# Last head group projected with duplicated rather than zero-padded channels, half-width packing of the last key and prompt projections, and an earlier vector-engine transpose of batch 1 in the prologue

A Trainium2 kernel in Tile, reviewed for correctness before it was run.

## The reference

~~~python
import numpy as np
import jax
import jax.numpy as jnp
def _softmax(x, axis=-1):
    return jax.nn.softmax(x, axis=axis)
def _gelu(x):
    return jax.nn.gelu(x, approximate=True)
def _silu(x):
    return jax.nn.silu(x)
def _sigmoid(x):
    return jax.nn.sigmoid(x)
def _layernorm(x, axis=-1, eps=1e-05):
    m = jnp.mean(x, axis=axis, keepdims=True)
    v = jnp.var(x, axis=axis, keepdims=True)
    return (x - m) / jnp.sqrt(v + eps)
def _scatter_add(tgt, idx, src, axis=0):
    return tgt.at[idx].add(src)
def _segment_sum(src, seg, n):
    return jax.ops.segment_sum(src, seg, n)
kernel_name = 'mk_xattn_seq_d1_seqx_r4_088bf2'
def setup_inputs(seed: int=0):
    np.random.seed(seed)
    _w = jnp.asarray
    def _rec_inputs():
        import jax
        import jax.numpy as jnp
        _rk = jax.random.key(seed)
        x = -0.000719 + 1.001 * jax.random.normal(jax.random.fold_in(_rk, 1), (8, 112, 320), jnp.float32)
        _lenS = 112 - jax.random.randint(jax.random.fold_in(_rk, 7), (8,), 0, max(1, 112 // 4) + 1, jnp.int32)
        _lenS2 = 375 - jax.random.randint(jax.random.fold_in(_rk, 8), (8,), 0, max(1, 375 // 4) + 1, jnp.int32)
        _ctx_2048P = jax.random.normal(jax.random.fold_in(_rk, 11), (8, 16, 512), jnp.float32)
        _ctx_2048c = jax.random.dirichlet(jax.random.fold_in(_rk, 511), 0.3 * jnp.ones((16,), jnp.float32), (8, 375))
        _ctx_2048t = jnp.einsum('bsk,bkd->bsd', _ctx_2048c, _ctx_2048P)
        _ctx_2048t = _ctx_2048t * jax.lax.rsqrt(jnp.mean(jnp.square(_ctx_2048t)) + 1e-12) * 0.953939
        ctx_2048 = 0.00257118 + 0.99863 * (_ctx_2048t + 0.3 * jax.random.normal(jax.random.fold_in(_rk, 611), (8, 375, 512), jnp.float32))
        fside_S_0 = jax.random.uniform(jax.random.fold_in(_rk, 12), (112,), jnp.float32, 0.0, 0.999706)
        return (x, ctx_2048, fside_S_0)
    x, ctx_2048, fside_S_0 = _rec_inputs()
    def _L0_xattn_setup():
        import jax, jax.numpy as jnp
        import numpy as np
        HEADS = 20
        NUM_TOKENS = 4
        IP_SCALE = 1.0
        SEM_SCALE = 0.5
        RESCALE = 1.0
        EPS = 1e-12
        def _l2norm(x, axis=-1):
            n = jnp.sqrt(jnp.sum(x * x, axis=axis, keepdims=True))
            return x / jnp.maximum(n, EPS)
        key = jax.random.key(seed)
        ks = jax.random.split(key, 10)
        B, S, C = (2, 256, 320)
        T, E = (81, 512)
        inp = {'hidden_states': jax.random.normal(ks[0], (B, S, C), jnp.float32), 'encoder_hidden_states': jax.random.normal(ks[1], (B, T, E), jnp.float32), 'spatial_mask': jax.random.uniform(ks[2], (S,), jnp.float32), 'W_q': jax.random.normal(ks[3], (C, C), jnp.float32) * C ** (-0.5), 'W_k': jax.random.normal(ks[4], (E, C), jnp.float32) * E ** (-0.5), 'W_v': jax.random.normal(ks[5], (E, C), jnp.float32) * E ** (-0.5), 'W_k_ip': jax.random.normal(ks[6], (E, C), jnp.float32) * E ** (-0.5), 'W_v_ip': jax.random.normal(ks[7], (E, C), jnp.float32) * E ** (-0.5), 'W_out': jax.random.normal(ks[8], (C, C), jnp.float32) * C ** (-0.5), 'b_out': jnp.zeros((C,), jnp.float32)}
        return inp
    _L0_xattn_all = _L0_xattn_setup()
    _L0_xattn_in = {k: v for k, v in _L0_xattn_all.items() if k in ('W_q', 'W_k', 'W_v', 'W_k_ip', 'W_v_ip', 'W_out', 'b_out')}
    del _L0_xattn_all
    return {'x': x, 'ctx_2048': ctx_2048, 'fside_S_0': fside_S_0, 'L0_xattn_W_q': _L0_xattn_in['W_q'], 'L0_xattn_W_k': _L0_xattn_in['W_k'], 'L0_xattn_W_v': _L0_xattn_in['W_v'], 'L0_xattn_W_k_ip': _L0_xattn_in['W_k_ip'], 'L0_xattn_W_v_ip': _L0_xattn_in['W_v_ip'], 'L0_xattn_W_out': _L0_xattn_in['W_out'], 'L0_xattn_b_out': _L0_xattn_in['b_out']}
def reference(x, ctx_2048, fside_S_0, L0_xattn_W_q, L0_xattn_W_k, L0_xattn_W_v, L0_xattn_W_k_ip, L0_xattn_W_v_ip, L0_xattn_W_out, L0_xattn_b_out):
    import jax
    import jax.numpy as jnp
    def _L0_xattn_ref(hidden_states, encoder_hidden_states, spatial_mask, W_q, W_k, W_v, W_k_ip, W_v_ip, W_out, b_out):
        import jax, jax.numpy as jnp
        import numpy as np
        HEADS = 20
        NUM_TOKENS = 4
        IP_SCALE = 1.0
        SEM_SCALE = 0.5
        RESCALE = 1.0
        EPS = 1e-12
        def _l2norm(x, axis=-1):
            n = jnp.sqrt(jnp.sum(x * x, axis=axis, keepdims=True))
            return x / jnp.maximum(n, EPS)
        B, S, C = hidden_states.shape
        H = HEADS
        Dh = C // H
        attn_scale = Dh ** (-0.5)
        residual = hidden_states
        text_ehs = encoder_hidden_states[:, :-NUM_TOKENS]
        ip_ehs = encoder_hidden_states[:, -NUM_TOKENS:]
        def heads(x):
            return x.reshape(B, -1, H, Dh).transpose(0, 2, 1, 3)
        q = heads(hidden_states @ W_q)
        k_t = heads(text_ehs @ W_k)
        v_t = heads(text_ehs @ W_v)
        scores_t = jnp.einsum('bhsd,bhtd->bhst', q, k_t) * attn_scale
        probs_t = jax.nn.softmax(scores_t, axis=-1)
        text_out = jnp.einsum('bhst,bhtd->bhsd', probs_t, v_t)
        text_out = text_out.transpose(0, 2, 1, 3).reshape(B, S, C)
        k_ip = heads(ip_ehs @ W_k_ip)
        v_ip = heads(ip_ehs @ W_v_ip)
        attn_scores = jnp.einsum('bhsd,bhnd->bhsn', q, k_ip) * attn_scale
        qsem = jnp.einsum('bhst,bte->bhse', probs_t, text_ehs)
        qsem = _l2norm(qsem)
        ip_n = _l2norm(ip_ehs)
        sem = jnp.einsum('bhse,bne->bhsn', qsem, ip_n)
        sem = jax.lax.stop_gradient(sem)
        fused = attn_scores + SEM_SCALE * sem
        probs_ip = jax.nn.softmax(fused, axis=-1)
        probs_ip = probs_ip * spatial_mask[None, None, :, None]
        ip_out = jnp.einsum('bhsn,bhnd->bhsd', probs_ip, v_ip)
        ip_out = ip_out.transpose(0, 2, 1, 3).reshape(B, S, C)
        out = text_out + IP_SCALE * ip_out
        out = out @ W_out + b_out
        out = out + residual
        return out / RESCALE
    x = _L0_xattn_ref(x, ctx_2048, fside_S_0, L0_xattn_W_q, L0_xattn_W_k, L0_xattn_W_v, L0_xattn_W_k_ip, L0_xattn_W_v_ip, L0_xattn_W_out, L0_xattn_b_out)
    return x
_drawn_inputs = setup_inputs
def setup_inputs(seed=0):
    import zlib
    import numpy as np
    out = dict(_drawn_inputs(seed))
    spreads = {'L0_xattn_b_out': (0.0, 0.1)}
    factors = {}
    for name, (base, spread) in spreads.items():
        noise = np.random.default_rng([zlib.crc32(name.encode()), seed]).standard_normal(out[name].shape)
        drawn = base * np.exp(spread * noise) if base else spread * noise
        out[name] = jnp.asarray(drawn.astype(out[name].dtype))
    for name, factor in factors.items():
        out[name] = (out[name] * factor).astype(out[name].dtype)
    return out
~~~

## The kernel before

This version passed the check below.

Parts that the change does not touch are left out, as marked.

~~~python
from contextlib import ExitStack
import concourse.bass as bass
import concourse.tile as tile
from concourse import mybir
from concourse.masks import make_identity
from concourse._compat import with_exitstack
F32 = mybir.dt.float32
AF = mybir.ActivationFunctionType
ALU = mybir.AluOpType
AX = mybir.AxisListType
HEADS = 20
NIP = 4
SEM_SCALE = 0.5
EPS = 1e-12
@with_exitstack
def kernel_body(
    ctx: ExitStack,
    tc: tile.TileContext,
    x: bass.AP,
    ehs: bass.AP,
    smask: bass.AP,
    w_q: bass.AP,
# ... lines 23 to 29 left out
):
    nc = tc.nc
    P = 128
    B, S, C = x.shape
    T, E = ehs.shape[1:]
    H = HEADS
    D = C // H
    TT = T - NIP
    NT = (T + P - 1) // P
    TP = NT * P
    NE = E // P
    HC = P // D
    NC = (C + P - 1) // P
    CP = NC * P
    FULL = C // P
    REST = C - FULL * P
    RG = 32
    HN = H * NIP
    VW = NIP + 1 + D
    UW = TT + VW
    UV = UW - D
    SCALE = D ** -0.5
    N = B * NIP
    LEAD = 2
    GROUP = 4
    NG = H // GROUP
    BLK = TP // RG
    QN = P // RG
    WC = [UW - c * P for c in range(NT)]
    GCOL = [sum(WC[:c]) for c in range(NT + 1)]
    GW = GCOL[NT]
    UCOL = QN * GW
    assert (H, D, NC, NT, P) == (20, 16, 3, 3, 128) and RG == 2 * D
    DEAL = ((0, 1, 2, 3), (3, 2, 1, 0), (0, 1, 2, 3))
    def dealt(b, c):
        return DEAL[c] if b > 0 else DEAL[0]
    groups = [[i * HC + 2 * a + r for a in range(GROUP)] for i in range(2) for r in range(2)]
    groups.append([2 * HC + a for a in range(GROUP)])
    const = ctx.enter_context(tc.tile_pool(name="const", bufs=1))
    io = ctx.enter_context(tc.tile_pool(name="io", bufs=2))
    work = ctx.enter_context(tc.tile_pool(name="work", bufs=2))
    small = ctx.enter_context(tc.tile_pool(name="small", bufs=3))
    dram = ctx.enter_context(tc.tile_pool(name="dram", bufs=2, space=bass.MemoryType.DRAM))
    ps_qd = ctx.enter_context(tc.tile_pool(name="ps_qd", bufs=4, space=bass.MemoryType.PSUM))
    ps_sc = ctx.enter_context(tc.tile_pool(name="ps_sc", bufs=2, space=bass.MemoryType.PSUM))
    ps_mm = ctx.enter_context(tc.tile_pool(name="ps_mm", bufs=2, space=bass.MemoryType.PSUM))
    turn = []
    pools = {"mm": ps_mm, "sc": ps_sc, "qd": ps_qd}
    def bank(name, spare=False):
        tag = turn.pop(0) if turn else "sc" if spare else "mm"
        return pools[tag].tile([P, 512], F32, tag=tag, name=name)
    engines = {mybir.EngineType.PE, mybir.EngineType.SP, mybir.EngineType.DVE}
    ctx.enter_context(tc.manual_schedule(engines=engines))
    prologue = ctx.enter_context(ExitStack())
    prologue.enter_context(tc.manual_schedule())
    x_sb = const.tile([S, B, C], F32, tag="x_sb", name="x_sb")
    wq_sb = const.tile([P, NC, CP], F32, tag="wq_sb", name="wq_sb")
    wk_sb = const.tile([P, NE, CP], F32, tag="wk_sb", name="wk_sb")
    wv_sb = const.tile([P, NE, C + REST], F32, tag="wv_sb", name="wv_sb")
    wip = work.tile([P, UCOL], F32, tag="u", name="wip")
    wkip_sb = wip[:, : NE * C].rearrange("p (e f) -> p e f", f=C)
    wvip_sb = wip[:, NE * C : 2 * NE * C].rearrange("p (e f) -> p e f", f=C)
    wo_sb = const.tile([P, NC, C], F32, tag="wo_sb", name="wo_sb")
    ip_sb = const.tile([N, E], F32, tag="ip_sb", name="ip_sb")
    sm_sb = const.tile([S, 1], F32, tag="sm_sb", name="sm_sb")
    bias_sb = const.tile([S, C], F32, tag="bias_sb", name="bias_sb")
    def load_channels(eng, t, w):
        eng.dma_start(t[:, :FULL, :C], w[: FULL * P, :].rearrange("(i p) f -> p i f", p=P))
        eng.dma_start(t[:REST, FULL, :C], w[FULL * P :, :])
    def load_embed(eng, t, w):
        eng.dma_start(t[:, :, :C], w.rearrange("(p e) f -> p e f", e=NE))
    def spread(eng, t):
        v = t[:, :, FULL * P :].rearrange("p k (a r d) -> p k a r d", r=2, d=D)
        for a in (3, 2, 1):
            eng.tensor_copy(v[:, :, a, 0, :], v[:, :, a // 2, a % 2, :])
        eng.memset(v[:, :, :, 1, :], 0.0)
    def chunk(t, e):
        return t.rearrange("t (p e) -> t e p", e=NE)[:, e, :]
    def load_ctx(b):
        ct = io.tile([P, NT, E], F32, tag="ct", name=f"ct_{b}")
        if b >= LEAD:
            v = ct.rearrange("p c e -> p (c e)").rearrange("p (j f) -> p j f", f=P)
            full = TT // RG
            nc.gpsimd.memset(v[:, full, :], 0.0)
            for a in range(QN):
                nc.sync.dma_start(
                    v[a * RG : (a + 1) * RG, :full, :],
                    ehs[b, : full * RG, a * P : (a + 1) * P].rearrange("(j i) f -> i j f", i=RG),
                )
            for a in range(QN):
                nc.sync.dma_start(
                    v[a * RG : a * RG + TT - full * RG, full, :],
                    ehs[b, full * RG : TT, a * P : (a + 1) * P],
                )
            return v
        for c in range(NT):
            rows = min(P, T - c * P)
            some = rows - rows % 16
            nc.sync.dma_start(ct[:some, c, :], ehs[b, c * P : c * P + some, :])
            if some < rows:
                nc.sync.dma_start(ct[some:rows, c, :], ehs[b, c * P + some : c * P + rows, :])
        return ct
    loaded = {0: load_ctx(0)}
    nc.scalar.dma_start(ip_sb, ehs[:, TT:, :])
    wv_in = work.tile([P, BLK, P], F32, tag="xgT", name="wv_in")
# ... lines 135 to 140 left out
    ident = const.tile([P, P], F32, tag="ident", name="ident")
    make_identity(nc, ident)
    nc.gpsimd.memset(wq_sb[REST:, FULL, :], 0.0)
    half = const.tile([P, 2, P], F32, tag="half", name="half")
# ... lines 145 to 149 left out
    hmask = const.tile([P, HC], F32, tag="hmask", name="hmask")
# ... lines 151 to 154 left out
    emask = const.tile([P, 2], F32, tag="emask", name="emask")
# ... lines 156 to 158 left out
    ug = const.tile([P, GCOL[NT]], F32, tag="ug", name="ug")
    for c in range(NT):
        nc.gpsimd.memset(ug[:, GCOL[c + 1] - D - 1 : GCOL[c + 1] - D], 1.0)
        nc.gpsimd.memset(ug[:, GCOL[c + 1] - D : GCOL[c + 1]], 0.0)
    NX = 2
    x_ring = []
    for i in range(NX):
        xt = const.tile([P, QN, TP], F32, tag=f"xg_{i}", name=f"xg_{i}")
        nc.gpsimd.memset(xt, 0.0)
        x_ring.append(xt)
    attn_ring = []
    for i in range(2):
        attn_ring.append(const.tile([S, CP], F32, tag=f"attn_{i}", name=f"attn_{i}"))
    k3 = const.tile([P, NT, GROUP, 2, D], F32, tag="k3", name="k3")
    def more_constants():
        halves(1)
        nc.gpsimd.memset(k3[:, :, :, 1, :], 0.0)
        nc.gpsimd.memset(wo_sb[REST:, FULL, :], 0.0)
        for at in attn_ring:
            nc.gpsimd.memset(at[:, C:], 0.0)
    ipT = const.tile([P, NE, N], F32, tag="ipT", name="ipT")
    ipnT = const.tile([P, NE, N], F32, tag="ipnT", name="ipnT")
    kip = const.tile([P, NC, N], F32, tag="kip", name="kip")
    kipb = const.tile([P, NC, HC, NIP], F32, tag="kipb", name="kipb")
    vipd = dram.tile([N, C], F32, tag="vipd", name="vipd", bufs=1)
    vipx = dram.tile([H, NIP, C], F32, tag="vipx", name="vipx", bufs=1)
    def order_values():
        wv_by = wv_sb[:, :, :C].rearrange("p e (a g d) -> p e a g d", g=NG, d=D)
        for i in range(FULL):
            nc.vector.tensor_copy(
                wv_by[:, :, :, 2 * i : 2 * i + 2, :],
                wv_in[:, :, i * P : (i + 1) * P].rearrange("p e (a r d) -> p e a r d", r=2, d=D),
            )
        nc.vector.tensor_copy(
            wv_by[:, :, :, 2 * FULL, :],
            wv_in[:, :, FULL * P :].rearrange("p e (a d) -> p e a d", d=D),
        )
    def normalised_prompts():
        sq = work.tile([N, E], F32, tag="ipn", name="ipsq", bufs=1)
        ss = small.tile([N, 1], F32, tag="ipss", name="ipss", bufs=1)
# ... lines 199 to 203 left out
        rn = small.tile([N, 1], F32, tag="iprn", name="iprn", bufs=1)
        nc.scalar.activation(rn, ss, AF.Sqrt)
        nc.vector.reciprocal(rn, rn)
        ipn = work.tile([N, E], F32, tag="ipn", name="ipn", bufs=1)
        nc.vector.tensor_scalar(ipn, ip_sb, rn, 0.5, op0=ALU.mult, op1=ALU.mult)
        yield
        for src, dst, n in ((ipn, ipnT, "n"), (ip_sb, ipT, "r")):
            ps = bank(f"ps_ipT{n}")
            for e in range(NE):
                nc.tensor.transpose(
                    ps[:, e * N : (e + 1) * N], chunk(src, e), ident[:N, :N]
                )
            nc.vector.tensor_copy(
                dst, ps[:, : NE * N].rearrange("p (e n) -> p e n", n=N)
            )
        yield
    def prompt_projections():
        ps = bank("ps_kv")
        for e in range(NE):
            for i, w in enumerate((wkip_sb, wvip_sb)):
                nc.tensor.matmul(
                    ps[i * N : (i + 1) * N, :C],
                    ipT[:, e, :],
                    w[:, e, :],
                    start=(e == 0),
                    stop=(e == NE - 1),
                )
        kv = work.tile([2 * N, C], F32, tag="vip", name="kv", bufs=1)
        nc.scalar.copy(kv, ps[: 2 * N, :C])
        k3p = k3[:N, 0]
        nc.gpsimd.tensor_copy(
            k3p[:, :, 0, :], kv[:N, FULL * P :].rearrange("n (a d) -> n a d", d=D)
        )
        yield
        ps = bank("ps_kipT")
        for i in range(NC):
            nc.tensor.transpose(
                ps[:, i * N : (i + 1) * N],
                kv[:N, i * P : (i + 1) * P] if i < FULL else k3p.rearrange("n a r d -> n (a r d)"),
                ident[:N, :N],
            )
        nc.scalar.copy(kip, ps[:, : NC * N].rearrange("p (i n) -> p i n", n=N))
        for i in range(NC):
            nc.vector.tensor_tensor(
                kipb[:, i],
                kip[:, i, :NIP].unsqueeze(1).to_broadcast([P, HC, NIP]),
                hmask.unsqueeze(2).to_broadcast([P, HC, NIP]),
                ALU.mult,
            )
        yield
        nc.sync.dma_start(vipd, kv[N:])
        yield
    queries = {}
    pairs = [[0]] + [list(range(b, min(b + 2, B))) for b in range(1, B, 2)]
    def project_queries(bs):
        n = len(bs)
        xT = work.tile([P, NC, 2 * S], F32, tag="xT", name=f"xT_{bs[0]}", bufs=1)
        qm = work.tile([P, NC, 2, 2 * S], F32, tag="qm", name=f"qm_{bs[0]}", bufs=2)
        qT = const.tile([P, NC, S], F32, tag="qT", name="qT") if bs[0] == 0 else None
        for j, b in enumerate(bs):
            queries[b] = (qT, qm, j)
        nc.gpsimd.memset(xT[REST:, FULL, :], 0.0)
        for i in range(NC):
            cn = min(P, C - i * P)
            if bs[0] == 0:
                ps = ps_qd.tile([P, 512], F32, tag="qd", name=f"ps_x_0_{i}")
            else:
                ps = bank(f"ps_x_{bs[0]}_{i}", spare=bs[0] > 1 and i > 0)
            for j, b in enumerate(bs):
                nc.tensor.transpose(
                    ps[:cn, j * S : (j + 1) * S], x_sb[:, b, i * P : i * P + cn], ident[:S, :S]
                )
            nc.scalar.copy(xT[:cn, i, : n * S], ps[:cn, : n * S])
            yield
        for i in range(NC):
            ps = bank(f"ps_q_{bs[0]}_{i}")
            for j in range(NC):
                nc.tensor.matmul(
                    ps[:, : n * S],
                    wq_sb[:, j, i * P : (i + 1) * P],
                    xT[:, j, : n * S],
                    start=(j == 0),
                    stop=(j == NC - 1),
                )
            for r in range(2 if i < FULL else 1):
                nc.vector.tensor_scalar_mul(
                    qm[:, i, r, : n * S], ps[:, : n * S], emask[:, r : r + 1]
                )
            if qT is not None:
                nc.scalar.copy(qT[:, i, :], ps[:, :S])
            yield
    st = {}
# ... lines 296 to 298 left out
    def begin(b):
        s = st[b] = dict(ct=loaded.pop(b))
        s["ctxT"] = work.tile([P, NE, TP], F32, tag="ctxT", name=f"ctxT_{b}")
        if b < LEAD:
            nc.gpsimd.memset(s["ctxT"][:, :, T:], 0.0)
        s["kT"] = work.tile([P, NC, T], F32, tag="kT", name=f"kT_{b}")
        s["k3"] = k3
        s["vd"] = dram.tile([TP, C], F32, tag="vd", name=f"vd_{b}")
        s["u"] = work.tile([P, UCOL], F32, tag="u", name=f"u_{b}")
        s["vr"] = work.tile([P, BLK, NG, D], F32, tag="vr", name=f"vr_{b}")
        s["ipl"] = work.tile([S, H, NIP], F32, tag="ipl", name=f"ipl_{b}")
        s["ss"] = work.tile([S, H], F32, tag="ss", name=f"ss_{b}")
        s["pvs"] = work.tile([S, H, VW], F32, tag="pvs", name=f"pvs_{b}")
        s["vip"] = work.tile([S, NIP, H, D], F32, tag="vipb", name=f"vip_{b}")
    def region(b, c):
        u = st[b]["u"].rearrange("p (q w) -> p q w", w=GW)
        return u[:, :, GCOL[c] : GCOL[c + 1]]
    def prompts_behind(b):
        nc.gpsimd.tensor_copy(
            st[b]["ctxT"][:, :, TT:T], ipnT[:, :, b * NIP : (b + 1) * NIP]
        )
    def transposed_context(b):
        begin(b)
        s = st[b]
        ct, ctxT = s["ct"], s["ctxT"]
        if b >= LEAD:
            for c in range(NT):
                some = slice(c * QN, (c + 1) * QN)
                nc.vector.transpose(
                    ctxT[:, :, c * P : (c + 1) * P].rearrange("p e (j i) -> p j e i", i=RG),
                    ct[:, some, :].rearrange("p j (k e) -> p j e k", e=NE),
                )
                if c == NT - 1:
                    prompts_behind(b)
                yield
            return
        for c in range(NT):
            rows = min(P, TT - c * P)
            ps = bank(f"ps_c_{b}_{c}")
            for e in range(NE):
                nc.tensor.transpose(
                    ps[:, e * P : e * P + rows],
                    chunk(ct[:, c, :], e)[:rows],
                    ident[:rows, :rows],
                )
            o = ctxT[:, :, c * P : c * P + rows]
            i = ps.rearrange("p (e t) -> p e t", t=P)[:, :, :rows]
            if c % 2:
                nc.vector.tensor_copy(o, i)
            else:
                nc.scalar.copy(o, i)
            yield
    def awake(n, end=False):
        ps = bank(f"ps_w_{n}", spare=not end)
        for _ in range(n):
            nc.tensor.matmul(ps[:, :P], ident, ident, start=True, stop=True)
    def first_gram():
        ctxT = st[0]["ctxT"]
        banks = []
        for c in range(NT):
            banks.append(ps_qd.tile([P, 512], F32, tag="qd", name=f"ps_g_0_{c}"))
            if c == NT - 1:
                nc.gpsimd.tensor_copy(ctxT[:, :, TT:T], ipnT[:, :, :NIP])
            c0, c1 = c * P, min(c * P + P, T)
            for r in range(c + 1):
                for e in range(NE):
                    nc.tensor.matmul(
                        banks[r][:, c0 - r * P : c1 - r * P],
                        ctxT[:, e, r * P : (r + 1) * P],
                        ctxT[:, e, c0:c1],
                        start=(e == 0),
                        stop=(e == NE - 1),
                    )
                if c == NT - 1:
                    doubled(banks[r], r, 0)
                yield
    def doubled(ps, c, h):
        t0 = c * P
        k = min(P, TT - t0)
        g = ug[:, GCOL[c] : GCOL[c] + T - t0]
        nc.scalar.mul(g, ps[:, : T - t0], 2.0)
        nc.gpsimd.tensor_tensor(g[:, :k], g[:, :k], half[:, h, :k], ALU.mult)
    def gram(b):
        ctxT = st[b]["ctxT"]
        for c in range(NT):
            t0 = c * P
            ps = bank(f"ps_g_{b}_{c}")
            for e in range(NE):
                for p, q in enumerate(DEAL[c]):
                    s0 = q * RG if e > 0 else 0
                    nc.tensor.matmul(
                        ps[p * RG : (p + 1) * RG, s0 : T - t0],
                        ctxT[:, e, t0 + q * RG : t0 + (q + 1) * RG],
                        ctxT[:, e, t0 + s0 : T],
                        start=(e == 0),
                        stop=(e == NE - 1),
                    )
            doubled(ps, c, c % 2)
            yield
    def gram_to_groups(b, blocks):
        for q in blocks:
            for a in range(GROUP):
                nc.sync.dma_start(
                    st[b]["u"][a * RG : (a + 1) * RG, q * GW : (q + 1) * GW],
                    ug[q * RG : (q + 1) * RG, :],
                )
    def keys(b):
        s = st[b]
        if b > 0:
            nc.gpsimd.tensor_copy(s["kT"][:, :, TT:], kip[:, :, b * NIP : (b + 1) * NIP])
        for i in range(NC):
            ps = bank(f"ps_k_{b}_{i}", spare=0 < b < B - 1 and i == FULL)
            if 0 < b < B - 1 and i == FULL:
                for c in range(NT):
                    rows = min(P, TT - c * P)
                    nc.tensor.transpose(
                        ps[:, c * P : c * P + rows],
                        s["k3"][:rows, c].rearrange("p a r d -> p (a r d)"),
                        ident[:rows, :rows],
                    )
                nc.scalar.copy(s["kT"][:, i, :TT], ps[:, :TT])
                yield
                return
            for e in range(NE):
                nc.tensor.matmul(
                    ps[:, :TT],
                    wk_sb[:, e, i * P : (i + 1) * P],
                    s["ctxT"][:, e, :TT],
                    start=(e == 0),
                    stop=(e == NE - 1),
                )
            nc.scalar.copy(s["kT"][:, i, :TT], ps[:, :TT])
            yield
    def last_keys(b, ps):
        s = st[b]
        for e in range(NE):
            nc.tensor.matmul(
                ps[:, :TT],
                wk_sb[:, e, FULL * P :],
                s["ctxT"][:, e, :TT],
                start=(e == 0),
                stop=(e == NE - 1),
            )
        nc.scalar.copy(s["kT"][:, FULL, :TT], ps[:, :TT])
    def values(b):
        s = st[b]
        s["vext"] = work.tile([P, NT, C + REST], F32, tag="vext", name=f"vext_{b}", bufs=1)
        ctxT, vext = s["ctxT"], s["vext"]
        w = C + REST if 0 < b < B - 1 else C
        for c in range(NT):
            ps = bank(f"ps_v_{b}_{c}")
            for e in range(NE):
                nc.tensor.matmul(
                    ps[:, :w],
                    ctxT[:, e, c * P : (c + 1) * P],
                    wv_sb[:, e, :w],
                    start=(e == 0),
                    stop=(e == NE - 1),
                )
            nc.scalar.copy(vext[:, c, :w], ps[:, :w])
            if w > C and c == NT - 1:
                nc.gpsimd.tensor_copy(
                    s["k3"][:, :, :, 0, :],
                    vext[:, :, C:].rearrange("p c (a d) -> p c a d", d=D),
                )
            yield
    def values_to_dram(b, eng, c0=0, c1=NT):
        s = st[b]
        if b == 0:
            eng.dma_start(
                s["vd"][c0 * P : c1 * P].rearrange("(c p) x -> p c x", p=P),
                s["vext"][:, c0:c1, :C],
            )
            return
        for c in range(c0, c1):
            q = 0
            while q < QN:
                p, n = DEAL[c].index(q), 1
                while q + n < QN and p + n < QN and DEAL[c][p + n] == q + n:
                    n += 1
                to = c * P + p * RG
                eng.dma_start(
                    s["vd"][to : to + n * RG], s["vext"][q * RG : (q + n) * RG, c, :C]
                )
                q += n
    def values_to_groups(b, c0=0, c1=NT):
        s = st[b]
        w = NG * D
# ... lines 487 to 503 left out
    def load_prompt_values_by_head():
        t = io.tile([P, NT, E], F32, tag="ct", name="bd")
# ... lines 506 to 509 left out
    def own_channels(bd):
        nc.gpsimd.memset(bd[:, C:], 0.0)
        v = bd[:, :C].rearrange("p (h d) -> p h d", d=D)
        for sign, base in ((1, 0), (-1, NIP - 1)):
# ... lines 514 to 521 left out
            )
    def placed(b, g, chunks=range(NT)):
        s = st[b]
        for c in chunks:
# ... lines 526 to 528 left out
    def prompt_logits(b):
        s = st[b]
        qT = queries[b][0]
        ps = bank(f"ps_ip_{b}")
        for i in range(NC):
            heads = slice(0, HC, 1) if i < FULL else slice(0, HC, 2)
            hn = min(HC, H - i * HC)
            nc.tensor.matmul(
                ps[:S, i * HC * NIP : (i * HC + hn) * NIP],
                qT[:, i, :],
                kipb[:, i, heads, :],
                start=True,
                stop=True,
            )
        nc.scalar.copy(s["ipl"], ps[:S, :HN].rearrange("p (h n) -> p h n", n=NIP))
        yield
    def scores(b, g, a, early=False, ps=None):
# ... lines 546 to 548 left out
        if early and (g + a // 2) % 2:
            ps = ps_qd.tile([P, 512], F32, tag="qd", name=f"ps_s_{b}_{g}_{a}")
        elif ps is None:
            ps = ps_sc.tile([P, 512], F32, tag="sc", name=f"ps_s_{b}_{g}_{a}")
        w = T if b > 0 else TT
        nc.tensor.matmul(
            ps[:S, :w],
            qm[a * RG : (a + 1) * RG, i, r, j * S : (j + 1) * S],
            s["kT"][a * RG : (a + 1) * RG, i, :w],
            start=True,
            stop=True,
        )
        s["sc", g, a] = ps
    def probabilities(b, g, a):
        s = st[b]
        ps = s.pop(("sc", g, a))
        nmx = small.tile([S, 1], F32, tag="nmx", name=f"nmx_{b}_{g}_{a}", bufs=8)
        nc.vector.tensor_reduce(nmx, ps[:S, :TT], AX.X, ALU.max, negate=True)
        if ("p", g) not in s:
            s["p", g] = work.tile([S, GROUP, TT], F32, tag="p", name=f"p_{b}_{g}", bufs=4)
        p = s["p", g][:, a, :]
        nc.scalar.activation(p, ps[:S, :TT], AF.Exp, bias=nmx)
        if b > 0:
            nc.scalar.copy(s["ipl"][:, groups[g][a], :], ps[:S, TT:T])
        xg = x_ring[(b * NG + g) % NX]
        rows = xg[a * RG : a * RG + S // QN, :, :TT]
        eng = nc.scalar if (b, g) == (B - 1, NG - 1) and a % 2 else nc.sync
        eng.dma_start(rows, p)
    def transposed(b, g, j0=0, j1=BLK):
# ... lines 578 to 580 left out
        if ("xT", g) not in st[b]:
            st[b]["xT", g] = work.tile([P, BLK, P], F32, tag="xgT", name=f"xgT_{b}_{g}")
        xT = st[b]["xT", g]
        n = BLK // (2 if b == B - 1 or (b, g) == (0, 0) or j1 - j0 < BLK else 1)
        for j in range(j0, j1, n):
# ... lines 586 to 588 left out
            )
    def product(b, g, j, heads):
        s = st[b]
        xT = s["xT", g]
# ... lines 593 to 603 left out
    def products_in(b, g, tags):
        st[b]["qd", g] = [
            pools[tag].tile([P, 512], F32, tag=tag, name=f"ps_qd_{b}_{g}_{a}")
            for a, tag in enumerate(tags)
        ]
    def multiplied(b, g):
# ... lines 610 to 614 left out
        del st[b]["xT", g]
    def value_sums(b, g, a0=0, a1=GROUP):
        s = st[b]
        for h, ps in list(zip(groups[g], s["qd", g]))[a0:a1]:
            nc.scalar.copy(s["pvs"][:, h, :], ps[:S, TT:UW])
    def shared(b, g, n):
        s = st[b]
        some = list(enumerate(zip(groups[g], s["qd", g])))[:n]
        t = work.tile([P, NE, TP], F32, tag="ctxT", name=f"shared_{b}_{g}")
# ... lines 624 to 634 left out
        yield
    def reduced(b, g, a0=0, a1=GROUP):
        s = st[b]
        for a, (h, ps) in list(enumerate(zip(groups[g], s["qd", g])))[a0:a1]:
# ... lines 639 to 653 left out
    def finish(b):
        s = st[b]
        eng = nc.gpsimd
        def sm(name):
            return small.tile([S, H], F32, tag=name, name=f"{name}_{b}", bufs=1)
        def sm4(name):
            return small.tile([S, H, NIP], F32, tag=name, name=f"{name}_{b}", bufs=1)
# ... lines 661 to 663 left out
        if "xb" not in s:
            s["xb"] = work.tile([S, C], F32, tag="xb", name=f"xb_{b}", bufs=1)
# ... lines 666 to 702 left out
        wv = work.tile([S, NIP, H, D], F32, tag="wv", name=f"wv_{b}", bufs=1)
# ... lines 704 to 720 left out
        aT = work.tile([P, NC, S], F32, tag="aT", name=f"aT_{b}")
# ... lines 722 to 729 left out
        ob = work.tile([S, C], F32, tag="ob", name=f"ob_{b}", bufs=1)
# ... lines 731 to 735 left out
    def ending(b, bd):
# ... lines 737 to 739 left out
        def sm(name):
            return small.tile([S, H], F32, tag=name, name=f"{name}_{b}", bufs=1)
        def sm4(name):
            return small.tile([S, H, NIP], F32, tag=name, name=f"{name}_{b}", bufs=1)
# ... lines 744 to 748 left out
        attn = attn_ring[b % 2]
        def divided(on, part):
            n = part.stop - part.start
            nc.vector.reciprocal(zr[:, part], z[:, part])
# ... lines 753 to 760 left out
        aT = work.tile([P, NC, S], F32, tag="aT", name=f"aT_{b}")
# ... lines 762 to 775 left out
        for i in range(NC):
            nc.tensor.transpose(
                ps[:, i * HN : (i + 1) * HN], bd[:HN, i * P : (i + 1) * P], ident[:HN, :HN]
            )
        bT = work.tile([P, NC, 2 * S], F32, tag="xT", name="bT", bufs=1)[:, :, :HN]
        nc.scalar.copy(bT, ps[:, : NC * HN].rearrange("p (i k) -> p i k", k=HN))
        yield
        z2, rn = sm("z2"), sm("rn")
        eng.tensor_tensor(z2, z, z, ALU.mult)
        nc.vector.scalar_tensor_tensor(rn, z2, EPS * EPS, s["ss"], ALU.mult, ALU.max)
        nc.scalar.activation(rn, rn, AF.Sqrt)
        nc.scalar.preload_act_table(AF.Exp)
        divided(nc.vector, slice(h0, H))
        yield
        turned_attention(range(FULL, NC))
        ps_bw = bank("ps_bw")
        for i in range(NC):
            own = slice(i * RG, min((i + 1) * RG, HN))
            nc.tensor.matmul(
                ps_bw[own, :C], bT[:, i, own], wo_sb[:, i, :], start=True, stop=True
            )
        parts = [slice(i * C // 2, (i + 1) * C // 2) for i in range(2)]
        ps_o = [bank(f"ps_o_{b}_0", spare=True)]
        ps_o.append(ps_qd.tile([P, 512], F32, tag="qd", name=f"ps_o_{b}_1"))
        def projected(chunks):
            for ps, part in zip(ps_o, parts):
                for i in chunks:
                    nc.tensor.matmul(
                        ps[:S, part], aT[:, i, :], wo_sb[:, i, part], start=(i == 0), stop=False
                    )
        projected(range(FULL))
        nc.vector.reciprocal(rn, rn)
        fu, ex, w = sm4("fu"), sm4("ex"), sm4("w")
# ... lines 809 to 814 left out
        bw = work.tile([S, NIP, H, D], F32, tag="wv", name="bw", bufs=1)
# ... lines 816 to 824 left out
        wT = work.tile([P, NE, TP], F32, tag="ctxT", name=f"wT_{b}")[:, 0, :S]
# ... lines 826 to 830 left out
        ob = work.tile([S, C], F32, tag="xb", name=f"ob_{b}", bufs=1)
# ... lines 832 to 835 left out
        yield
    def drain(*gens):
        for gen in gens:
            for _ in gen:
                pass
    steps = [(b, g) for b in range(B) for g in range(NG)]
    gens = {}
    def run(key, make, pieces=1):
        if key not in gens:
            gens[key] = make()
# ... lines 846 to 852 left out
    next(context)
    nc.scalar.preload_act_table(AF.Exp)
    awake(3)
    next(context)
    next(products)
    next(prompts)
    next(context)
    order_values()
    drain(products)
    gram_to_groups(0, range(QN - 1))
    run(("v", 0), lambda: values(0))
    run(("q", 0), lambda: project_queries(pairs[0]), 3)
    run(("v", 0), None, 2)
    values_to_dram(0, nc.scalar)
    spread(nc.gpsimd, wq_sb)
    nc.gpsimd.tensor_copy(wv_sb[:, :, C:], wk_sb[:, :, FULL * P : C])
    spread(nc.gpsimd, wk_sb)
    run(("q", 0), None)
    run(("k", 0), lambda: keys(0))
    run(("q", 0), None)
    values_to_groups(0)
    for a in range(GROUP):
        scores(0, 0, a, early=True)
        probabilities(0, 0, a)
    gram_to_groups(0, (QN - 1,))
    run(("q", 0), None)
    turn[:] = ["mm", "qd", "qd"]
    drain(transposed_context(1))
    prompts_behind(1)
    for a in range(GROUP):
        scores(0, 1, a, early=True)
        probabilities(0, 1, a)
    load_embed(nc.sync, wkip_sb, w_k_ip)
    load_embed(nc.sync, wvip_sb, w_v_ip)
    transposed(0, 0)
    placed(0, 0)
    run(("k", 0), None, 2)
    more_constants()
    run(("g", 1), lambda: gram(1))
    prologue.close()
    ctx.enter_context(
        tc.manual_schedule(
# ... lines 895 to 897 left out
    def f(b, pieces=1):
        if b >= 0:
            run(("f", b), lambda: finish(b), pieces)
    def k(b, pieces=1):
        run(("k", b), lambda: keys(b), pieces)
    def v(b, pieces=1):
        run(("v", b), lambda: values(b), pieces)
    def gr(b, pieces=1):
        run(("g", b), lambda: gram(b), pieces)
    def q(b, pieces=1):
        for bs in pairs:
            if bs[0] == b:
                run(("q", b), lambda: project_queries(bs), pieces)
    def turned(b, pieces=1):
        if LEAD <= b < B:
            run(("c", b), lambda: transposed_context(b), pieces)
    LOW, HIGH = (0, 1), (2, 3)
    def coming_scores(n, heads, tag):
        for a in heads:
            ps = pools[tag].tile([P, 512], F32, tag=tag, name=f"ps_s_{n}_{a}")
            scores(*steps[n], a, ps=ps)
    def coming_probabilities(n, heads):
        for a in heads:
            probabilities(*steps[n], a)
# ... lines 922 to 975 left out
    def moved(b, g):
        nb = b + 1
        if b % 2 == 0:
            if g in (1, 2):
                gram_to_groups(nb, (g - 1,))
            if g == 3:
                todo = [lambda: gram_to_groups(nb, (3,)), lambda: values_to_groups(nb)]
                for move in reversed(todo) if nb == B - 1 else todo:
                    move()
        else:
            if g in (0, 1):
                gram_to_groups(nb, (g,))
            if g == 2:
                values_to_groups(nb, 0, 2)
    def behind(n):
        b, g = steps[n]
        nb = b + 1
        two = steps[n + 1 : min(n + 3, len(steps) - NG + 1)]
        def tr(i):
            if i < len(two):
                transposed(*two[i], 0, BLK // (1 + i))
        if b % 2 == 0 and g == 0:
            if n == 0:
                turn[:] = ["sc", "mm", "qd", "mm"]
                nc.sync.dma_start(x_sb[:, 1:5, :], x[1:5].rearrange("b s c -> s b c"))
            else:
                turn[:] = ["qd"] * 4 + ["mm"]
                k(b)
                f(b - 1)
                if b - 1 < B - 2:
                    prompt_values(b - 1)
            if n:
                gr(nb)
            tr(0)
            gr(nb, 2)
            if n:
                f(b - 1)
            else:
                run(("pp",), prompt_projections)
            v(nb)
            tr(1)
# ... lines 1017 to 1023 left out
        elif b % 2 == 0 and g == 2:
            turn[:] = ["qd"] * (6 + (b == 0)) + ["mm"]
            gram_to_groups(nb, (2,))
            if b == 0:
                run(("pp",), None)
            k(nb)
            q(nb, 3)
# ... lines 1031 to 1034 left out
            if b == 0:
                run(("pp",), None)
            tr(1)
            values_to_dram(nb, nc.sync)
            if b == 0:
                nc.sync.dma_start(x_sb[:, 5:, :], x[5:].rearrange("b s c -> s b c"))
        elif b % 2 == 0 and nb < B - 1:
            turn[:] = ["qd"] * (4 + (b > 0)) + ["mm", "mm"]
            turned(b + 2)
            q(nb)
            if b > 0:
                f(b - 1)
            else:
                run(("t", b), lambda: prompt_logits(b))
            k(nb)
            tr(0)
            if b > 0:
                f(b - 1)
            gr(nb + 1, 3)
            tr(1)
            if b > 0:
# ... lines 1056 to 1059 left out
        elif b % 2 == 0:
            turn[:] = ["qd"] * 4 + ["mm"]
            q(nb, 2)
            f(b - 1)
            k(nb)
            nc.scalar.preload_act_table(AF.Sqrt)
            tr(0)
            f(b - 1, 2)
            prompt_values(b)
            f(b, 2)
        elif g == 1:
            turn[:] = ["qd"] * 4 + ["mm"]
            gram_to_groups(nb, (2,))
            q(b)
            k(b)
            k(nb)
            tr(0)
            f(b - 1)
            v(nb)
            tr(1)
            v(nb)
            f(b - 1, 3)
            values_to_dram(nb, nc.sync, 0, 2)
            if b == B - 3:
                prompt_values_by_head()
        else:
            turn[:] = ["qd"] * 3 + ["sc"]
            v(nb)
            f(b - 1)
            values_to_dram(nb, nc.sync, 2)
            tr(0)
            k(nb)
# ... lines 1092 to 1117 left out
    def coming(g, heads):
        for a in heads:
            if g == 1:
                ps = ps_qd.tile([P, 512], F32, tag="qd", name=f"ps_s_{b}_{g + LEAD}_{a}")
# ... lines 1122 to 1130 left out
    for g in range(NG):
        if g == 1:
            run(("f", b - 2), None)
            last_keys(b, ps_sc.tile([P, 512], F32, tag="sc", name=f"ps_k_{b}_{FULL}"))
# ... lines 1135 to 1187 left out
_INS = [
# ... lines 1189 to 1199 left out
_OUTS = [((8, 112, 320), "float32")]
def kernel(**inputs):
# ... lines 1202 to 1208 left out
    for name in _INS:
        a = _np.ascontiguousarray(inputs[name])
        arrays[f"in_{name}_dram"] = a
        args.append(
            nc.dram_tensor(
# ... lines 1214 to 1216 left out
    for i, (shape, dtype) in enumerate(_OUTS):
        dt = _mybir.dt.from_np(_np.dtype(dtype))
        args.append(nc.dram_tensor(f"out_{i}_dram", shape, dt, kind="ExternalOutput").ap())
# ... lines 1220 to 1225 left out
~~~

## The change

The four heads of the last channel chunk no longer get zero-spread weights. Their query weights, keys and prompt keys are duplicated into the upper 64 partitions, the even/odd mask picks the head, and the group order becomes 16, 18, 17, 19. The last key projection then needs only 64 weight columns, so two token halves share one PSUM bank, and the prompt projections are packed the same way into four 32-row strips. Batch 1 now uses the 32×32 vector transpose like later batches. Its Gram product finishes in the prologue, and several loads move to the GpSimd queue.

~~~diff
--- before.py
+++ after.py
@@ -44,8 +44,9 @@
     FULL = C // P
     REST = C - FULL * P
     RG = 32
     HN = H * NIP
+    KH = (TT + 1) // 2
     VW = NIP + 1 + D
     UW = TT + VW
     UV = UW - D
     SCALE = D ** -0.5
@@ -63,9 +64,9 @@
     DEAL = ((0, 1, 2, 3), (3, 2, 1, 0), (0, 1, 2, 3))
     def dealt(b, c):
         return DEAL[c] if b > 0 else DEAL[0]
     groups = [[i * HC + 2 * a + r for a in range(GROUP)] for i in range(2) for r in range(2)]
-    groups.append([2 * HC + a for a in range(GROUP)])
+    groups.append([2 * HC + 2 * (a % 2) + a // 2 for a in range(GROUP)])
     const = ctx.enter_context(tc.tile_pool(name="const", bufs=1))
     io = ctx.enter_context(tc.tile_pool(name="io", bufs=2))
     work = ctx.enter_context(tc.tile_pool(name="work", bufs=2))
     small = ctx.enter_context(tc.tile_pool(name="small", bufs=3))
@@ -83,10 +84,10 @@
     prologue = ctx.enter_context(ExitStack())
     prologue.enter_context(tc.manual_schedule())
     x_sb = const.tile([S, B, C], F32, tag="x_sb", name="x_sb")
     wq_sb = const.tile([P, NC, CP], F32, tag="wq_sb", name="wq_sb")
-    wk_sb = const.tile([P, NE, CP], F32, tag="wk_sb", name="wk_sb")
-    wv_sb = const.tile([P, NE, C + REST], F32, tag="wv_sb", name="wv_sb")
+    wk_sb = const.tile([P, NE, C], F32, tag="wk_sb", name="wk_sb")
+    wv_sb = const.tile([P, NE, C], F32, tag="wv_sb", name="wv_sb")
     wip = work.tile([P, UCOL], F32, tag="u", name="wip")
     wkip_sb = wip[:, : NE * C].rearrange("p (e f) -> p e f", f=C)
     wvip_sb = wip[:, NE * C : 2 * NE * C].rearrange("p (e f) -> p e f", f=C)
     wo_sb = const.tile([P, NC, C], F32, tag="wo_sb", name="wo_sb")
@@ -97,18 +98,13 @@
         eng.dma_start(t[:, :FULL, :C], w[: FULL * P, :].rearrange("(i p) f -> p i f", p=P))
         eng.dma_start(t[:REST, FULL, :C], w[FULL * P :, :])
     def load_embed(eng, t, w):
         eng.dma_start(t[:, :, :C], w.rearrange("(p e) f -> p e f", e=NE))
-    def spread(eng, t):
-        v = t[:, :, FULL * P :].rearrange("p k (a r d) -> p k a r d", r=2, d=D)
-        for a in (3, 2, 1):
-            eng.tensor_copy(v[:, :, a, 0, :], v[:, :, a // 2, a % 2, :])
-        eng.memset(v[:, :, :, 1, :], 0.0)
     def chunk(t, e):
         return t.rearrange("t (p e) -> t e p", e=NE)[:, e, :]
     def load_ctx(b):
         ct = io.tile([P, NT, E], F32, tag="ct", name=f"ct_{b}")
-        if b >= LEAD:
+        if b > 0:
             v = ct.rearrange("p c e -> p (c e)").rearrange("p (j f) -> p j f", f=P)
             full = TT // RG
             nc.gpsimd.memset(v[:, full, :], 0.0)
             for a in range(QN):
@@ -168,12 +164,10 @@
         x_ring.append(xt)
     attn_ring = []
     for i in range(2):
         attn_ring.append(const.tile([S, CP], F32, tag=f"attn_{i}", name=f"attn_{i}"))
-    k3 = const.tile([P, NT, GROUP, 2, D], F32, tag="k3", name="k3")
     def more_constants():
         halves(1)
-        nc.gpsimd.memset(k3[:, :, :, 1, :], 0.0)
         nc.gpsimd.memset(wo_sb[REST:, FULL, :], 0.0)
         for at in attn_ring:
             nc.gpsimd.memset(at[:, C:], 0.0)
     ipT = const.tile([P, NE, N], F32, tag="ipT", name="ipT")
@@ -188,12 +182,12 @@
             nc.vector.tensor_copy(
                 wv_by[:, :, :, 2 * i : 2 * i + 2, :],
                 wv_in[:, :, i * P : (i + 1) * P].rearrange("p e (a r d) -> p e a r d", r=2, d=D),
             )
-        nc.vector.tensor_copy(
-            wv_by[:, :, :, 2 * FULL, :],
-            wv_in[:, :, FULL * P :].rearrange("p e (a d) -> p e a d", d=D),
-        )
+        last = wv_in[:, :, FULL * P :].rearrange("p e (u v d) -> p e u v d", v=2, d=D)
+        for v in range(2):
+            nc.vector.tensor_copy(wv_by[:, :, 2 * v : 2 * v + 2, 2 * FULL, :], last[:, :, :, v, :])
+    parts = [slice(n * C // 2, (n + 1) * C // 2) for n in range(2)]
     def normalised_prompts():
         sq = work.tile([N, E], F32, tag="ipn", name="ipsq", bufs=1)
         ss = small.tile([N, 1], F32, tag="ipss", name="ipss", bufs=1)
         nc.vector.tensor_tensor_reduce(
@@ -220,28 +214,27 @@
     def prompt_projections():
         ps = bank("ps_kv")
         for e in range(NE):
             for i, w in enumerate((wkip_sb, wvip_sb)):
-                nc.tensor.matmul(
-                    ps[i * N : (i + 1) * N, :C],
-                    ipT[:, e, :],
-                    w[:, e, :],
-                    start=(e == 0),
-                    stop=(e == NE - 1),
-                )
-        kv = work.tile([2 * N, C], F32, tag="vip", name="kv", bufs=1)
-        nc.scalar.copy(kv, ps[: 2 * N, :C])
-        k3p = k3[:N, 0]
-        nc.gpsimd.tensor_copy(
-            k3p[:, :, 0, :], kv[:N, FULL * P :].rearrange("n (a d) -> n a d", d=D)
-        )
+                for n, part in enumerate(parts):
+                    m = 2 * i + n
+                    nc.tensor.matmul(
+                        ps[m * N : (m + 1) * N, : C // 2],
+                        ipT[:, e, :],
+                        w[:, e, part],
+                        start=(e == 0),
+                        stop=(e == NE - 1),
+                    )
+        kv = work.tile([P, CP], F32, tag="vip", name="kv", bufs=1)
+        nc.scalar.copy(kv[:N, parts[0]], ps[:N, : C // 2])
+        nc.scalar.copy(kv[:N, parts[1]], ps[N : 2 * N, : C // 2])
+        nc.scalar.copy(kv[2 * N :, : C // 2], ps[2 * N :, : C // 2])
+        nc.gpsimd.tensor_copy(kv[:N, C:], kv[:N, FULL * P : C])
         yield
         ps = bank("ps_kipT")
         for i in range(NC):
             nc.tensor.transpose(
-                ps[:, i * N : (i + 1) * N],
-                kv[:N, i * P : (i + 1) * P] if i < FULL else k3p.rearrange("n a r d -> n (a r d)"),
-                ident[:N, :N],
+                ps[:, i * N : (i + 1) * N], kv[:N, i * P : (i + 1) * P], ident[:N, :N]
             )
         nc.scalar.copy(kip, ps[:, : NC * N].rearrange("p (i n) -> p i n", n=N))
         for i in range(NC):
             nc.vector.tensor_tensor(
@@ -250,9 +243,11 @@
                 hmask.unsqueeze(2).to_broadcast([P, HC, NIP]),
                 ALU.mult,
             )
         yield
-        nc.sync.dma_start(vipd, kv[N:])
+        for n, part in enumerate(parts):
+            m = 2 + n
+            nc.sync.dma_start(vipd[:, part], kv[m * N : (m + 1) * N, : C // 2])
         yield
     queries = {}
     pairs = [[0]] + [list(range(b, min(b + 2, B))) for b in range(1, B, 2)]
     def project_queries(bs):
@@ -284,9 +279,9 @@
                     xT[:, j, : n * S],
                     start=(j == 0),
                     stop=(j == NC - 1),
                 )
-            for r in range(2 if i < FULL else 1):
+            for r in range(2):
                 nc.vector.tensor_scalar_mul(
                     qm[:, i, r, : n * S], ps[:, : n * S], emask[:, r : r + 1]
                 )
             if qT is not None:
@@ -298,12 +293,11 @@
             loaded[b] = load_ctx(b)
     def begin(b):
         s = st[b] = dict(ct=loaded.pop(b))
         s["ctxT"] = work.tile([P, NE, TP], F32, tag="ctxT", name=f"ctxT_{b}")
-        if b < LEAD:
+        if b == 0:
             nc.gpsimd.memset(s["ctxT"][:, :, T:], 0.0)
         s["kT"] = work.tile([P, NC, T], F32, tag="kT", name=f"kT_{b}")
-        s["k3"] = k3
         s["vd"] = dram.tile([TP, C], F32, tag="vd", name=f"vd_{b}")
         s["u"] = work.tile([P, UCOL], F32, tag="u", name=f"u_{b}")
         s["vr"] = work.tile([P, BLK, NG, D], F32, tag="vr", name=f"vr_{b}")
         s["ipl"] = work.tile([S, H, NIP], F32, tag="ipl", name=f"ipl_{b}")
@@ -320,9 +314,9 @@
     def transposed_context(b):
         begin(b)
         s = st[b]
         ct, ctxT = s["ct"], s["ctxT"]
-        if b >= LEAD:
+        if b > 0:
             for c in range(NT):
                 some = slice(c * QN, (c + 1) * QN)
                 nc.vector.transpose(
                     ctxT[:, :, c * P : (c + 1) * P].rearrange("p e (j i) -> p j e i", i=RG),
@@ -358,8 +352,11 @@
         for c in range(NT):
             banks.append(ps_qd.tile([P, 512], F32, tag="qd", name=f"ps_g_0_{c}"))
             if c == NT - 1:
                 nc.gpsimd.tensor_copy(ctxT[:, :, TT:T], ipnT[:, :, :NIP])
+                load_embed(nc.gpsimd, wkip_sb, w_k_ip)
+                load_embed(nc.gpsimd, wvip_sb, w_v_ip)
+                nc.gpsimd.dma_start(x_sb[:, 1:5, :], x[1:5].rearrange("b s c -> s b c"))
             c0, c1 = c * P, min(c * P + P, T)
             for r in range(c + 1):
                 for e in range(NE):
                     nc.tensor.matmul(
@@ -405,21 +402,10 @@
     def keys(b):
         s = st[b]
         if b > 0:
             nc.gpsimd.tensor_copy(s["kT"][:, :, TT:], kip[:, :, b * NIP : (b + 1) * NIP])
-        for i in range(NC):
-            ps = bank(f"ps_k_{b}_{i}", spare=0 < b < B - 1 and i == FULL)
-            if 0 < b < B - 1 and i == FULL:
-                for c in range(NT):
-                    rows = min(P, TT - c * P)
-                    nc.tensor.transpose(
-                        ps[:, c * P : c * P + rows],
-                        s["k3"][:rows, c].rearrange("p a r d -> p (a r d)"),
-                        ident[:rows, :rows],
-                    )
-                nc.scalar.copy(s["kT"][:, i, :TT], ps[:, :TT])
-                yield
-                return
+        for i in range(FULL):
+            ps = bank(f"ps_k_{b}_{i}")
             for e in range(NE):
                 nc.tensor.matmul(
                     ps[:, :TT],
                     wk_sb[:, e, i * P : (i + 1) * P],
@@ -428,40 +414,43 @@
                     stop=(e == NE - 1),
                 )
             nc.scalar.copy(s["kT"][:, i, :TT], ps[:, :TT])
             yield
+        last_keys(b, bank(f"ps_k_{b}_{FULL}", spare=0 < b < B - 1))
+        yield
     def last_keys(b, ps):
         s = st[b]
         for e in range(NE):
-            nc.tensor.matmul(
-                ps[:, :TT],
-                wk_sb[:, e, FULL * P :],
-                s["ctxT"][:, e, :TT],
-                start=(e == 0),
-                stop=(e == NE - 1),
-            )
-        nc.scalar.copy(s["kT"][:, FULL, :TT], ps[:, :TT])
+            for n in range(2):
+                nc.tensor.matmul(
+                    ps[n * REST : (n + 1) * REST, : min((n + 1) * KH, TT) - n * KH],
+                    wk_sb[:, e, FULL * P :],
+                    s["ctxT"][:, e, n * KH : min((n + 1) * KH, TT)],
+                    start=(e == 0),
+                    stop=(e == NE - 1),
+                )
+        for n in range(2):
+            t = slice(n * KH, min((n + 1) * KH, TT))
+            for m in range(2):
+                nc.scalar.copy(
+                    s["kT"][m * REST : (m + 1) * REST, FULL, t],
+                    ps[n * REST : (n + 1) * REST, : t.stop - t.start],
+                )
     def values(b):
         s = st[b]
-        s["vext"] = work.tile([P, NT, C + REST], F32, tag="vext", name=f"vext_{b}", bufs=1)
+        s["vext"] = work.tile([P, NT, C], F32, tag="vext", name=f"vext_{b}", bufs=1)
         ctxT, vext = s["ctxT"], s["vext"]
-        w = C + REST if 0 < b < B - 1 else C
         for c in range(NT):
             ps = bank(f"ps_v_{b}_{c}")
             for e in range(NE):
                 nc.tensor.matmul(
-                    ps[:, :w],
+                    ps[:, :C],
                     ctxT[:, e, c * P : (c + 1) * P],
-                    wv_sb[:, e, :w],
+                    wv_sb[:, e, :],
                     start=(e == 0),
                     stop=(e == NE - 1),
                 )
-            nc.scalar.copy(vext[:, c, :w], ps[:, :w])
-            if w > C and c == NT - 1:
-                nc.gpsimd.tensor_copy(
-                    s["k3"][:, :, :, 0, :],
-                    vext[:, :, C:].rearrange("p c (a d) -> p c a d", d=D),
-                )
+            nc.scalar.copy(vext[:, c, :], ps[:, :C])
             yield
     def values_to_dram(b, eng, c0=0, c1=NT):
         s = st[b]
         if b == 0:
@@ -530,14 +519,13 @@
         s = st[b]
         qT = queries[b][0]
         ps = bank(f"ps_ip_{b}")
         for i in range(NC):
-            heads = slice(0, HC, 1) if i < FULL else slice(0, HC, 2)
             hn = min(HC, H - i * HC)
             nc.tensor.matmul(
                 ps[:S, i * HC * NIP : (i * HC + hn) * NIP],
                 qT[:, i, :],
-                kipb[:, i, heads, :],
+                kipb[:, i, :hn, :],
                 start=True,
                 stop=True,
             )
         nc.scalar.copy(s["ipl"], ps[:S, :HN].rearrange("p (h n) -> p h n", n=NIP))
@@ -550,8 +538,10 @@
             ps = ps_qd.tile([P, 512], F32, tag="qd", name=f"ps_s_{b}_{g}_{a}")
         elif ps is None:
             ps = ps_sc.tile([P, 512], F32, tag="sc", name=f"ps_s_{b}_{g}_{a}")
         w = T if b > 0 else TT
+        if i == FULL:
+            r = a // 2
         nc.tensor.matmul(
             ps[:S, :w],
             qm[a * RG : (a + 1) * RG, i, r, j * S : (j + 1) * S],
             s["kT"][a * RG : (a + 1) * RG, i, :w],
@@ -793,9 +783,8 @@
             own = slice(i * RG, min((i + 1) * RG, HN))
             nc.tensor.matmul(
                 ps_bw[own, :C], bT[:, i, own], wo_sb[:, i, :], start=True, stop=True
             )
-        parts = [slice(i * C // 2, (i + 1) * C // 2) for i in range(2)]
         ps_o = [bank(f"ps_o_{b}_0", spare=True)]
         ps_o.append(ps_qd.tile([P, 512], F32, tag="qd", name=f"ps_o_{b}_1"))
         def projected(chunks):
             for ps, part in zip(ps_o, parts):
@@ -858,16 +847,15 @@
     next(prompts)
     next(context)
     order_values()
     drain(products)
+    drain(transposed_context(1))
     gram_to_groups(0, range(QN - 1))
     run(("v", 0), lambda: values(0))
     run(("q", 0), lambda: project_queries(pairs[0]), 3)
     run(("v", 0), None, 2)
     values_to_dram(0, nc.scalar)
-    spread(nc.gpsimd, wq_sb)
-    nc.gpsimd.tensor_copy(wv_sb[:, :, C:], wk_sb[:, :, FULL * P : C])
-    spread(nc.gpsimd, wk_sb)
+    nc.gpsimd.tensor_copy(wq_sb[:, :, C:], wq_sb[:, :, FULL * P : C])
     run(("q", 0), None)
     run(("k", 0), lambda: keys(0))
     run(("q", 0), None)
     values_to_groups(0)
@@ -875,21 +863,17 @@
         scores(0, 0, a, early=True)
         probabilities(0, 0, a)
     gram_to_groups(0, (QN - 1,))
     run(("q", 0), None)
-    turn[:] = ["mm", "qd", "qd"]
-    drain(transposed_context(1))
-    prompts_behind(1)
     for a in range(GROUP):
         scores(0, 1, a, early=True)
         probabilities(0, 1, a)
-    load_embed(nc.sync, wkip_sb, w_k_ip)
-    load_embed(nc.sync, wvip_sb, w_v_ip)
     transposed(0, 0)
     placed(0, 0)
     run(("k", 0), None, 2)
     more_constants()
-    run(("g", 1), lambda: gram(1))
+    turn[:] = ["mm", "mm", "sc"]
+    run(("g", 1), lambda: gram(1), NT)
     prologue.close()
     ctx.enter_context(
         tc.manual_schedule(
             engines=engines | {mybir.EngineType.Activation, mybir.EngineType.Pool}
@@ -995,21 +979,21 @@
             if i < len(two):
                 transposed(*two[i], 0, BLK // (1 + i))
         if b % 2 == 0 and g == 0:
             if n == 0:
-                turn[:] = ["sc", "mm", "qd", "mm"]
-                nc.sync.dma_start(x_sb[:, 1:5, :], x[1:5].rearrange("b s c -> s b c"))
+                turn[:] = ["qd", "mm"]
             else:
                 turn[:] = ["qd"] * 4 + ["mm"]
                 k(b)
+                nc.scalar.preload_act_table(AF.Sqrt)
                 f(b - 1)
                 if b - 1 < B - 2:
                     prompt_values(b - 1)
             if n:
                 gr(nb)
             tr(0)
-            gr(nb, 2)
             if n:
+                gr(nb, 2)
                 f(b - 1)
             else:
                 run(("pp",), prompt_projections)
             v(nb)
@@ -1035,10 +1019,10 @@
             if b == 0:
                 run(("pp",), None)
             tr(1)
             values_to_dram(nb, nc.sync)
-            if b == 0:
-                nc.sync.dma_start(x_sb[:, 5:, :], x[5:].rearrange("b s c -> s b c"))
+            if b == 2:
+                nc.gpsimd.dma_start(x_sb[:, 5:, :], x[5:].rearrange("b s c -> s b c"))
         elif b % 2 == 0 and nb < B - 1:
             turn[:] = ["qd"] * (4 + (b > 0)) + ["mm", "mm"]
             turned(b + 2)
             q(nb)
@@ -1071,8 +1055,9 @@
             turn[:] = ["qd"] * 4 + ["mm"]
             gram_to_groups(nb, (2,))
             q(b)
             k(b)
+            nc.scalar.preload_act_table(AF.Sqrt)
             k(nb)
             tr(0)
             f(b - 1)
             v(nb)
~~~

## The check

The check is the build for the chip, then a run in the instruction-level simulator with its race detector on. The run must end, and the outputs must be finite and agree with the reference within bounds. The ways it can end:

A. it passes
B. a data race: two accesses to the same memory (SBUF, PSUM or DRAM) that nothing orders, a PSUM bank conflict among them
C. a semaphore race: a wait that different increments can meet, or an increment or clear that is not ordered with a wait and can change what the wait sees
D. deadlock or hang: instructions wait on each other for ever, whether the build finds the cycle, the simulator stops, or the run times out
E. NaN or inf turns up in an output or on the way
F. wrong values: finite, but they differ from the reference by more than the check allows
G. a read of memory that was never written or still holds another tile's data, or an access out of bounds
H. the build refuses the kernel: no space, an operand or instruction that the hardware rules do not allow, or a check of the builder such as low-precision accumulation
I. the chip stops the program with an error

## The review, before the run

**Head order.** The new group is `16 + 2*(a%2) + a//2`, which gives 16, 18, 17, 19. In chunk 2, rows 0–63 hold heads 16–19 and rows 64–127 repeat them. With `r = a // 2` and rows `a*32..a*32+31`, the nonzero `qm` rows are:
- a=0: rows 0–15, head 16.
- a=1: rows 32–47, head 18.
- a=2: rows 80–95, head 17.
- a=3: rows 112–127, head 19.

All four match. `qm[:, FULL, 1]` is now written by `for r in range(2)`. `order_values` puts head 16+2u+v at a=2v+u, the same order. `kipb[:, i, :hn, :]` takes mask columns 0–3 for chunk 2, so the repeated rows of `qT` meet zeros.

**Last keys.** KH=186, so the halves are 186 and 185 columns. Outputs sit at partitions 0–63 and 64–127. The two accumulation groups interleave in one bank, but the Trainium skill's PSUM page makes `first_mm` clear per bank and 32-partition quadrant, so neither erases the other. Four scalar copies fill every row and token of `kT[:, FULL, :TT]`. The shifts are whole 64-partition halves.

**Prompt projections.** Strips m=0..3 hold K-left, K-right, V-left and V-right, each [32,160]. `kv[:N]` columns 0–383 are all written before the three transposes. `vipd` reads rows 64–127, columns 0–159, all written. The generator still yields three times and takes two banks.

**Uninitialised reads.** The `wq_sb[:, :, C:]` copy reads rows 64–127 of chunk 2, which the earlier memset covers. For batch 1, block 11 of `ct` is zeroed before its 19 rows arrive. The vector transpose therefore writes tokens 371–383, and `prompts_behind` then fills 371–374. Dropping the `ctxT[:, :, T:]` memset for b=1 is safe.

**Lifetime of `ctxT`.** This place needs the most work. The third key piece now reads `ctxT` for the middle batches, so the tile lives longer with `bufs=2`. For even b that piece is the first PE work of `behind(b, 0)`. Batch b+2 cannot need its slot until after that. For odd b the piece is in the g==1 branch, which shows no `turned` call. The next odd context is first read by `gr(nb)` in the following g==0 step. At most two contexts are live. In the ending, `ctxT_6` is already free.

**Slots of tag `u`.** First writes are now `wip`, `u_0`, `u_1`. `u_1` is first written in `moved(0, 1)`. `wip` is last read by the projection matmuls in `behind(0)`, so one of the two slots is free in time.

**PSUM banks.** The removed PE transposes took `["mm","qd","qd"]` along with them. `["mm","mm","sc"]` is used up exactly by three Gram pieces. `behind(0)` then takes `qd` for `ps_kv` and `mm` for the value piece. The third key piece still calls `bank` once, so later `turn` lists stay aligned.

**`ug` and `half`.** `gram(1)` comes after `halves(1)` and after the last `gram_to_groups(0, ...)` in code, so the tracked write-after-read holds. Batch 1's `gr` calls are all gone from the loop.

**Loads.** `x_sb[:, 1:5]` loads earlier. `x_sb[:, 5:]` loads at b=2, and its first reader is the query projection for batches 5 and 6, at b=4. The loads on GpSimd need no cast.

**Space.** `wk_sb`, `wv_sb`, `vext` and `k3` shrink or go, and `kv` grows by 256 bytes per partition.

**Numerics.** The sums are the same; only placement changes. The extra table preloads affect time only.

**Least trust.** The unseen body of `shared` and the ending deserve it. A strided or contiguous slice that takes slot a of the last group for head 16+a would break under 16, 18, 17, 19. The visible loops unpack `h` head by head, and the set is still 16–19.

Chances: A 84%, B 2%, C 1%, D 4%, E 1%, F 4%, G 2%, H 2%, I 0%.

Forecast: A

## The result

The version passed the check. It also gave the right result on a Trainium2 chip.

## Which parts matter

Each of these was run through the same check:

- the change without its part at lines 435 to 554 (from `nc.tensor.matmul(`) of the kernel before: was refused by the build ("AssertionError: matmul output partition dimension mismatch: expected 64 (lhsT free dimension), but got 128 /   line 870, in kernel_body: run(("k", 0), None, 2) /   line 834, in run: next(gens[key], None)")
- the change without its part at lines 891 to 1075 (from `run(("g", 1), lambda: gram(1))`) of the kernel before: passed the check

## Why

The change holds because each packed or duplicated operand has a matching writer, and the new positions of early work still follow their inputs in code order.

**Head order.** The last group is now `2 * HC + 2 * (a % 2) + a // 2`, which gives 16, 18, 17, 19. Rows 64–127 of chunk 2 repeat heads 16–19, so slot a reads rows `a * RG` onward, and `r = a // 2` picks the 16-row half. That gives head 16 at rows 0–15, 18 at 32–47, 17 at 80–95 and 19 at 112–127. `order_values` puts head 16+2u+v at slot 2v+u, the same order. A slip in one of these three places would pair one head's probabilities with another head's values or put a head's result in another head's place, with finite wrong numbers as the result (not run).

**Duplicates.** Three writers must fill the upper 64 rows.
- Queries: `nc.gpsimd.tensor_copy(wq_sb[:, :, C:], wq_sb[:, :, FULL * P : C])` stands after the three transpose pieces of `project_queries(pairs[0])` and before its matmul pieces.
- Keys: `last_keys` copies each token half to both row halves of `kT`, four copies in all.
- Prompt keys: `kv[:N, C:]` is filled before the transposes.

For `kipb`, the mask keeps one 16-row block per head, and `kipb[:, i, :hn, :]` takes four heads of chunk 2.

**Narrow weights and the new key matmul.** `wk_sb` lost its spread columns, so `wk_sb[:, e, FULL * P :]` has 64 columns. The run without the part from line 435 to 554 was refused: "expected 64 (lhsT free dimension), but got 128". The 64-row outputs `ps[n * REST : (n + 1) * REST, ...]` are therefore needed with the narrower `wk_sb`. That run stopped in the key projection, so it says nothing about the other edits in the part, `r = a // 2` among them.

**Interleaved groups in one bank.** In `last_keys` two accumulation groups are open at once, on partitions 0–63 and 64–127. In `prompt_projections` four are open, on 32-row strips. The Trainium skill's page "PSUM — Partial Sum Buffer" says a group's first matmul clears the written bits of its bank only in the 32-partition quadrants it writes. N = 32 and REST = 64 fall exactly on those borders. Two open groups that shared a quadrant could erase each other's sums (not run).

**Batch 1's earlier transpose.** `drain(transposed_context(1))` now follows `drain(products)`. Its `prompts_behind(1)` reads `ipnT`, which `first_gram` already reads in its last chunk, so `ipnT` is written earlier in the code. The memset of `v[:, full, :]` zeroes tokens 371–383 of the batch, so the transpose covers the columns that `nc.gpsimd.memset(s["ctxT"][:, :, T:], 0.0)` no longer clears for batch 1.

**Slots of tag `u`.** First writes are now in the order `wip`, `u_0`, `u_1`. `u_1` takes its slot at its first write, in `moved(0, 1)`. The last reads of `wip` are in the first piece of `prompt_projections`, in `behind(0)`, so a slot can come free first.

**Placement.** The run without the part from line 891 to 1075 passed. The moved Gram pieces, the new bank lists there, the later `x_sb[:, 5:]` load and the table preloads there are therefore not needed for the right result. In that version `x_sb[:, 1:5]` was loaded twice without harm.

**Not settled.** The third key piece now reads `ctxT` in the middle batches too, which lengthens that tile's life. Not every line that starts a new context is printed. The pass shows that the two slots suffice, while the exact margin is not shown.

## On a chip

This version also gave the right result on a Trainium2 chip, so its values are confirmed beyond the simulator. Nothing shown settles its speed: the PSUM page of the Trainium skill describes how the written bits behave on silicon, but no timing of this version is shown.

## The review in hindsight

The forecast was right. The step that decided it was the row table under "Head order", checked against `order_values`, together with the quadrant argument for the two key halves. Those are places where a slip would have given finite wrong numbers or erased partial sums.

Two closures were thinner than they read. "`prompts_behind` then fills 371–374" did not ask whether `ipnT` was ready at the earlier call; `drain(products)` just above it answers that, because `first_gram` reads `ipnT` too. "at most two contexts are live" leaned on the lack of a `turned` call in one printed branch, while other branches are not printed in full. The conclusion stood, but the printed lines do not prove all of it.

The review also did not state that the `wq_sb` duplicate must land before the matmul pieces of the query projection. The code does place it there.

## What to carry to other kernels

When a zero-padded operand becomes a duplicated one, list every reader of the padded rows and find the line that fills them for each, including the selector that picks the right copy. When two accumulation groups that both begin with `start=True` are open at once in one PSUM bank, check that no 32-partition quadrant holds output of both, since the written bits are cleared per bank and quadrant. When a weight tile loses columns, follow it to each matmul's output rows: here the build refused the narrower weights with the old 128-row output.
